# A change to a kernel

A Trainium2 kernel in raw Bass. Each change is traced through the code before it is run; then its result is given, and at the end why.

## The inputs

The reference program's inputs, by name, type and shape:

~~~text
x: float32 [16, 256, 128]
ctx_512: float32 [16, 64, 64]
L0_attn_qkv_w: float32 [128, 384]
L0_attn_qkv_b: float32 [384]
L0_attn_out_w: float32 [128, 128]
L0_attn_out_b: float32 [128]
L0_xattn_Wk: float32 [128, 128]
L0_xattn_bk: float32 [128]
L0_xattn_Wq: float32 [128, 128]
L0_xattn_bq: float32 [128]
L0_xattn_Wv: float32 [128, 128]
L0_xattn_bv: float32 [128]
L0_xattn_Wck: float32 [64, 128]
L0_xattn_bck: float32 [128]
L0_xattn_Wcq: float32 [128, 128]
L0_xattn_bcq: float32 [128]
L0_xattn_Wcv: float32 [64, 128]
L0_xattn_bcv: float32 [128]
L0_xattn_Wp: float32 [128, 128]
L0_xattn_bp: float32 [128]
L0_ffn_gate_w: float32 [128, 4]
L0_ffn_gate_b: float32 [4]
L0_ffn_dp_w1: float32 [128, 64]
L0_ffn_dp_b1: float32 [64]
L0_ffn_dp_w2: float32 [64, 1]
L0_ffn_dp_b2: float32 [1]
L0_ffn_ew1: float32 [4, 128, 256]
L0_ffn_eb1: float32 [4, 256]
L0_ffn_ew2: float32 [4, 256, 128]
L0_ffn_eb2: float32 [4, 128]
L1_attn_Wqkv: float32 [384, 128]
L1_attn_bqkv: float32 [384]
L1_attn_Wgate: float32 [128, 128]
L1_attn_bgate: float32 [128]
L1_attn_Wout: float32 [128, 128]
L1_attn_bout: float32 [128]
L1_attn_pos_bias: float32 [68, 16]
L1_attn_offsets: int32 [68]
L1_xattn_Wq: float32 [128, 128]
L1_xattn_Wkv: float32 [256, 64]
L1_xattn_Wo: float32 [128, 128]
L1_ffn_Wg: float32 [128, 8]
L1_ffn_gamma: float32 [8, 128]
L1_ffn_beta: float32 [8, 128]
L1_ffn_W1: float32 [8, 128, 512]
L1_ffn_b1: float32 [8, 512]
L1_ffn_W2: float32 [8, 512, 128]
L1_ffn_b2: float32 [8, 128]
L2_attn_Wqkv_w: float32 [384, 128]
L2_attn_Wqkv_b: float32 [384]
L2_attn_out_w: float32 [128, 128]
L2_attn_out_b: float32 [128]
L2_xattn_Wq: float32 [128, 128]
L2_xattn_bq: float32 [128]
L2_xattn_Wk: float32 [64, 128]
L2_xattn_bk: float32 [128]
L2_xattn_Wv: float32 [64, 128]
L2_xattn_bv: float32 [128]
L2_xattn_Wo: float32 [128, 128]
L2_xattn_bo: float32 [128]
L2_ffn_g1: float32 [128]
L2_ffn_w_qkv: float32 [128, 384]
L2_ffn_w_o: float32 [128, 128]
L2_ffn_g2: float32 [128]
L2_ffn_w_router: float32 [128, 8]
L2_ffn_w1: float32 [8, 128, 256]
L2_ffn_w2: float32 [8, 256, 128]
L3_attn_w_qkv: float32 [384, 128]
L3_attn_w_proj: float32 [128, 128]
L3_attn_b_proj: float32 [128]
L3_xattn_Wq: float32 [128, 1024]
L3_xattn_Wk: float32 [64, 1024]
L3_xattn_Wv: float32 [64, 1024]
L3_xattn_Wo: float32 [1024, 128]
L3_xattn_bo: float32 [128]
L3_ffn_keys: float32 [16, 128]
L3_ffn_w1: float32 [16, 512, 128]
L3_ffn_b1: float32 [16, 512]
L3_ffn_w2: float32 [16, 128, 512]
L3_ffn_b2: float32 [16, 128]
L3_ffn_rw: float32 [16, 128]
L3_ffn_rb: float32 [16]
~~~

## The kernel

This version passes the check below. Parts that the changes do not touch are left out, as marked.

~~~python
import concourse.bass as bass
from concourse import mybir
from contextlib import ExitStack
import numpy as np
F32 = mybir.dt.float32
BF16 = mybir.dt.bfloat16
I32 = mybir.dt.int32
ALU = mybir.AluOpType
ACT = mybir.ActivationFunctionType
AX = mybir.AxisListType
NCH = 8
STOP = 13
# ... lines 13 to 20 left out
    def __init__(self, sem):
        self.sem, self.total = sem, 0
class Ev:
    def __init__(self, count, n, unit=1):
        self.sem, self.base, self.n, self.unit = count.sem, count.total, n, unit
        count.total += n * unit
    def at(self, i):
        assert 0 <= i < self.n, (i, self.n)
        return self.sem, self.base + (i + 1) * self.unit
    def inc(self):
        return self.sem, 1
class DmaEv:
    def __init__(self, counts, n, per):
        self.slots = [Ev(c, len(range(s, n, len(counts))), 16 * per) for s, c in enumerate(counts)]
    def at(self, i):
        return self.slots[i % len(self.slots)].at(i // len(self.slots))
    def inc(self, i):
        return self.slots[i % len(self.slots)].sem, 16
class Step:
    def __init__(self, sem):
        self.sem, self.n = sem, 0
    def inc(self):
        self.n += 1
        return self.sem, 1
    def now(self):
        return self.sem, self.n
# ... lines 47 to 51 left out
        self.X = sb("X", [128, 32, 128])
        self.XT = sb("XT", [128, 4096])
        self.PS = ctx.enter_context(nc.psum_tensor("ps", [128, 8, 512], F32))
        self.WB = sb("WB", [128, 4352])
        self.idf = sb("idf", [128, 128])
# ... lines 57 to 68 left out
        self.FF = [sb(f"FF{i}", [128, 512]) for i in range(2)]
        self.GG = sb("GG", [128, 512])
        self.HH = [sb(f"HH{i}", [128, 3, 512], BF16) for i in range(3)]
# ... lines 72 to 74 left out
        self.TV = sb("TV", [128, 512])
        self.PT = sb("PT", [128, 4, 1024])
# ... lines 77 to 88 left out
        self.dv = Step(self.sem("dve_step"))
        self.po = Step(self.sem("pool_step"))
# ... lines 91 to 98 left out
    def count(self, name):
        if name not in self.counts:
            self.counts[name] = Count(self.sem(name))
        return self.counts[name]
    def ev(self, name, n, unit=1):
        return Ev(self.count(name), n, unit)
    def landings(self, name, ring, n, per):
        return DmaEv([self.count(f"{name}{i}") for i in range(ring)], n, per)
    def xt(self, c):
        return self.XT[:, 512 * c:512 * c + 512]
    def xc(self, c):
        return self.X[:, 4 * c:4 * c + 4, :]
# ... lines 111 to 118 left out
    def __init__(self, K, half, names, whole=False):
        self.K, self.names, self.ap = K, names, {}
# ... lines 121 to 137 left out
        self.at = self.landed.at(0)
# ... lines 139 to 143 left out
def head_weights(K, half, pre, extra=()):
# ... lines 145 to 147 left out
class Begin:
    def __init__(self, K):
        self.K = K
        self.const = K.ev("const_in", 1, 16 * 4)
        self.xt = K.landings("block_in", 8, 8, 1)
        self.ones = K.ev("inputs_in", 1, 16 * 6)
        self.rows = K.landings("block_in", 8, 8, 1)
        self.late = K.ev("late_in", 1, 16 * 10)
        self.patterns, self.tabled = K.ev("dve_set", 1), K.ev("row_table", 1, 16 * 13)
        K.row_table = K.nc.dram_tensor("stack_rows", (13, 2048), F32).ap()
        self.set = K.ev("dve_set", 1)
    def sp_chunk(self, e, c):
        K = self.K
        e.dma_start(K.xt(c), K.A["xT"][:, 512 * c:512 * c + 512]).then_inc(*self.xt.inc(c))
    def sp(self, e):
        K, A = self.K, self.K.A
# ... lines 164 to 176 left out
        K = self.K
# ... lines 178 to 182 left out
        K = self.K
# ... lines 184 to 186 left out
    def sp_context(self, e):
        K, A = self.K, self.K.A
# ... lines 189 to 198 left out
        K = self.K
# ... lines 200 to 206 left out
        K = self.K
        rows = K.X[0:1, 0:13, :].bitcast(BF16)
        for at, value in ((0, NEG), (5, MASKED)):
# ... lines 210 to 228 left out
        for ev in (self.const, self.ones, self.set):
# ... lines 230 to 233 left out
    def __init__(self, K, kind, W, g=None, turned=True, bank=7, out=None):
        self.K, self.kind, self.W, self.g, self.turn, self.bank = K, kind, W, g, turned, bank
        n = 16 if kind == "rms" else 8
        own, twice = kind == "own", kind in ("rms", "keep")
        self.biased = K.ev("x_biased", 0 if own or W["ob"] is None else 8)
        self.out = out or K.ev("out_proj", 0 if own else 8)
        self.rr = K.ev("residual", 0 if own else 8)
        self.seed = K.ev("root_seed", n)
        self.root = K.ev("root", n)
        self.x = K.ev("x_ready", 8)
        self.square = K.ev("square", 8 * (kind == "keep"))
        self.rows_out = None
        self.rows_in = None
        self.scaled = K.ev("rms_scaled", 8 * twice)
        self.turned = K.ev("x_turned", 8 * turned)
        self.xt = K.ev("xt_ready", 8 * turned)
# ... lines 250 to 265 left out
        self.K.pj = self.rr.at(c)
    def dve_residual(self, e, c):
        K = self.K
# ... lines 269 to 282 left out
        K = self.K
# ... lines 284 to 286 left out
    def dve_moments(self, e, c):
        K, n, rr = self.K, self.norm(c), self.rows(c)
        for i in range(4):
            k = e.bn_stats(K.BS[n % 2][:, i, :], rr[:, i, :])
        k.then_inc(*K.dv.inc())
        e.wait_ge(*K.dv.now())
        for i in range(4):
            k = e.bn_aggr(K.MV[n % 2][:, i, :], K.BS[n % 2][:, i, :])
        k.then_inc(*K.dv.inc())
        self.dve_seed(e, n, K.MV[n % 2][:, :, 1], LN_EPS)
    def dve_seed(self, e, n, v, eps):
        K = self.K
# ... lines 299 to 302 left out
    def pool_root(self, e, c, second=False):
        K, n = self.K, self.norm(c, second)
        e.wait_ge(*self.seed.at(n))
        if n >= 2:
            used = self.scaled if second else self.x
            e.wait_ge(*used.at(c - 1 if self.kind == "rms" else c - 2))
        newton(e, K, K.NW[n % 2], K.RSD[n % 2][:, 0:4]).then_inc(*self.root.inc())
    def dve_norm(self, e, c):
        K, n = self.K, self.norm(c)
        rr = self.rows(c)
        e.wait_ge(*self.root.at(n))
        for i in range(4):
            k = e.tensor_scalar(K.X[:, 4 * c + i, :], rr[:, i, :], K.MV[n % 2][:, i, 0:1], K.RSD[n % 2][:, i:i + 1],
                                ALU.subtract, ALU.mult)
        k.then_inc(*self.x.inc())
    def pool_square(self, e, c):
        K = self.K
# ... lines 320 to 328 left out
        K, n = self.K, self.norm(c, True)
# ... lines 330 to 343 left out
        K, n = self.K, self.norm(c, True)
# ... lines 345 to 352 left out
        K = self.K
# ... lines 354 to 359 left out
        K.pj = self.xt.at(c)
    def act_turn(self, e, c):
        K = self.K
# ... lines 363 to 428 left out
    def at(self, g, off):
        return self.unit_at.get(g - off)
# ... lines 431 to 484 left out
        K = self.K
# ... lines 486 to 490 left out
    def act_hi(self, e, n, src, ready, parts=128):
        K = self.K
# ... lines 493 to 501 left out
        K = self.K
# ... lines 503 to 514 left out
    def stack(self, e, n, order, dst, pitch=48, steps=range(6), halves=(0, 1)):
# ... lines 516 to 526 left out
        K = self.K
# ... lines 528 to 543 left out
        K = self.K
# ... lines 545 to 551 left out
        K = self.K
# ... lines 553 to 563 left out
        K = self.K
# ... lines 565 to 569 left out
        K = self.K
# ... lines 571 to 579 left out
        K = self.K
# ... lines 581 to 593 left out
        K = self.K
# ... lines 595 to 606 left out
        K = self.K
# ... lines 608 to 614 left out
        K = self.K
# ... lines 616 to 624 left out
        K = self.K
# ... lines 626 to 638 left out
        K = self.K
# ... lines 640 to 645 left out
    def __init__(self, K, st, W, second, late=False):
        self.K, self.st, self.W, self.late = K, st, W, late
        self.second = second
        self.kone = K.ev("kc_ones", 1, 16)
        self.vzero = K.ev("vb_zero", 1)
        self.vone = K.ev("vb_ones", 1)
        self.kp = K.ev("kc_proj", 2)
        self.kf = K.ev("kc_flat", 2)
        self.k1 = K.ev("kc_even", 2)
        self.k2 = K.ev("kc_odd", 2)
        self.vp = K.ev("vb_proj", 4)
        self.va = K.ev("vb_set", 4 if W["cvb"] is None else 0)
        self.vd = K.ev("vb_set", 0 if W["cvb"] is None else 4)
# ... lines 659 to 669 left out
        K, W = self.K, self.W
# ... lines 671 to 691 left out
        K, st = self.K, self.st
# ... lines 693 to 696 left out
        K, st = self.K, self.st
# ... lines 698 to 701 left out
        K, W = self.K, self.W
# ... lines 703 to 709 left out
        K, W, st = self.K, self.W, self.st
# ... lines 711 to 738 left out
        K, W = self.K, self.W
# ... lines 740 to 773 left out
        K = self.K
# ... lines 775 to 784 left out
class SelfAttention(Heads):
    LE, MBT, CMBT, TV, GATE = 12, 9, 11, (5, 9, 11), 8
    def __init__(self, K, prev, W, mode, rope=False, reps=1, gate=False, cross=False, kind="ln", g=None, lead=0, ring=0, begin=None):
        self.K, self.prev, self.W, self.mode, self.rope = K, prev, W, mode, rope
        self.lead, self.ring, self.next, self.leading, self.late = lead, ring, None, False, False
        if lead:
            prev.next = self
        self.reps, self.gate, self.cross, self.begin = reps, gate, cross, begin
        self.causal = mode in ("causal", "bias")
        self.width = 384 if self.causal else 512
        LE, L = self.LE, 10 if cross else 8
        P = 52 if cross else 32
        rows = sorted((L * (b if reps == 1 else 4 * (reps * (b // 4) + r) + b % 4), b, r) for b in range(16) for r in range(reps))
# ... lines 798 to 808 left out
        self.last = {b // 2: u for u, (b, r) in enumerate(units) if r == reps - 1 and b % 2 == 1}
# ... lines 810 to 820 left out
        self.scale = MASK_SCALE if mode == "add" else RS8
# ... lines 822 to 824 left out
        self.proj = K.ev("proj", 2 * nff if rope else nff)
# ... lines 826 to 850 left out
        self.tail = Tail(K, kind, W, g)
        self.tail.rows_in = begin and begin.rows
        self.tail.turn_off = 9 if kind == "keep" else self.TURN
        self.bias = BiasSetup(K, self, W) if mode == "bias" else None
# ... lines 855 to 862 left out
        rows = []
# ... lines 864 to 872 left out
        rows.sort(key=lambda r: r[0])
# ... lines 874 to 878 left out
        for n, (s, kind, key) in enumerate(rows):
# ... lines 880 to 906 left out
        K, W, m = self.K, self.W, self.ff_of[n]
# ... lines 908 to 915 left out
        K.pj = self.took.at(i) if self.rope else self.ff_at(m)
    def act_proj(self, e, n, kind, key):
        K, W, m = self.K, self.W, self.ff_of[n]
# ... lines 919 to 923 left out
        scale = self.scale_q if kind == "q" else 1.0
# ... lines 925 to 933 left out
        e.activation(b, b, ACT.Copy, bias=0.0, scale=self.scale_q).then_inc(*self.K.ac.inc())
        e.wait_ge(*self.K.ac.now())
    def dve_rope(self, e, n, kind, key, part):
        K, W, m = self.K, self.W, self.ff_of[n]
# ... lines 938 to 948 left out
        K, m = self.K, self.ff_of[n]
# ... lines 950 to 967 left out
        K = self.K
# ... lines 969 to 991 left out
        K, i = self.K, self.set(key)
        self.qk_free(e, key)
        order, dst = (SPLIT_Q, K.QS[i]) if kind == "q" else (SPLIT_K, K.KS[i])
        self.stack(e, n, order, dst, 64, range(6), (1,))
    def sp_stack_rows(self, e, kind, c):
        K, i = self.K, self.set(c)
# ... lines 998 to 1008 left out
        K = self.K
# ... lines 1010 to 1016 left out
        K = self.K
# ... lines 1018 to 1024 left out
        K = self.K
# ... lines 1026 to 1030 left out
        K.pj = (self.vact if self.W["vb"] is None else self.vdve).at(c)
# ... lines 1032 to 1037 left out
        K = self.K
# ... lines 1039 to 1043 left out
        K = self.K
# ... lines 1045 to 1056 left out
        K, mode = self.K, self.mode
# ... lines 1058 to 1065 left out
        parts = [(0, 0, 128), (1, 128, 256)] if self.causal else [(0, 0, 256), (1, 256, 256)]
        m = (16 + 4 * self.cross) * u + 2 * s
        rows = self.mrow
# ... lines 1069 to 1079 left out
        K, mode = self.K, self.mode
# ... lines 1081 to 1095 left out
        K = self.K
# ... lines 1097 to 1100 left out
        part = slice(64 * i, 64 * i + 64)
        tri = K.tri[part, 2 * (self.mode == "add") + turned:2 * (self.mode == "add") + turned + 1, :].to_broadcast([64, 2, 64])
        return e.matmul(blocks[:, :, 64 * sub:64 * sub + 64], K.idh[sub][part, :], tri, start=False, stop=sub == 1)
    def dve_max(self, e, u, s):
        K = self.K
        n = self.nm * u
        for i in range(2):
# ... lines 1108 to 1111 left out
            if self.causal:
                k = e.tensor_reduce(K.M3[n % 2][:, hh, 0:3], mx[:, 0:384].rearrange("p (a k) -> p a k", a=3),
                                    axis=AX.X, op=ALU.max)
            else:
                k = e.tensor_reduce(K.M3[n % 2][:, hh, 0:2], mx.rearrange("p (a k) -> p a k", a=2),
                                    axis=AX.X, op=ALU.max)
# ... lines 1118 to 1141 left out
        K = self.K
# ... lines 1143 to 1149 left out
        K = self.K
# ... lines 1151 to 1157 left out
        K = self.K
# ... lines 1159 to 1168 left out
        K = self.K
# ... lines 1170 to 1176 left out
    def pe_exp(self, e, u, s):
        K, mode = self.K, self.mode
# ... lines 1179 to 1186 left out
        rows = self.mrow + 2
# ... lines 1188 to 1196 left out
        K, mode = self.K, self.mode
# ... lines 1198 to 1211 left out
        K = self.K
# ... lines 1213 to 1223 left out
        K = self.K
# ... lines 1225 to 1243 left out
        K = self.K
# ... lines 1245 to 1249 left out
        K.pj = self.gadd.at(u)
    def dve_gate_bias(self, e, u):
        K = self.K
# ... lines 1253 to 1261 left out
        e.activation(o2, o2, ACT.Tanh, bias=0.0, scale=0.5).then_inc(*self.gexp.inc())
# ... lines 1263 to 1276 left out
    def dve_norm(self, e, u, h):
        K = self.K
        f = self.nf * u + h
        if h == 0 and u >= 2:
            e.wait_ge(*self.oot.at(u - 2))
        if h < 2:
            k = self.dve_normalise(e, f, K.OO[u % 2], h)
        else:
            if u > 0:
                e.wait_ge(*self.oo.at(u - 1))
            k = self.dve_normalise_cross(e, f, K.OC)
        k.then_inc(*self.nrm.inc())
# ... lines 1289 to 1332 left out
    def pe_slot(self, e, g):
        K, LE = self.K, self.LE
# ... lines 1335 to 1409 left out
    def act_slot(self, e, g):
        K, LE = self.K, self.LE
# ... lines 1412 to 1461 left out
    def dve_slot(self, e, g):
        K, LE = self.K, self.LE
# ... lines 1464 to 1505 left out
    def pool_slot(self, e, g):
        K, LE = self.K, self.LE
# ... lines 1508 to 1528 left out
    def sp_slot(self, e, g):
        K, LE = self.K, self.LE
# ... lines 1531 to 1561 left out
class BiasSetup:
    def __init__(self, K, st, W):
# ... lines 1564 to 1713 left out
class CrossAttention(Heads):
    LE, turns = 5, 5
    def __init__(self, K, prev, W, kind="ln", g=None, lead=0, late=False):
# ... lines 1717 to 1858 left out
    def pe_slot(self, e, g):
        K, LE = self.K, self.LE
# ... lines 1861 to 1891 left out
    def act_slot(self, e, g):
        K, LE = self.K, self.LE
# ... lines 1894 to 2022 left out
class Gates:
    def __init__(self, K, prev, W, E, kind, top=0):
# ... lines 2025 to 2078 left out
    def act_logits(self, e, c):
        n, to = (5, self.RAW) if self.kind == "L0" else (8, self.LG)
# ... lines 2081 to 2217 left out
class Capacity:
    ROUNDS = 15
    def __init__(self, K, prev, W, GW):
        self.K, self.prev, self.W, self.GW = K, prev, W, GW
        self.laid, self.blocks = K.ev("expert_h_dve", 1), K.ev("expert_h_dve", 1)
        self.turned = K.ev("expert_h_act", 1)
        self.count, self.total = K.ev("expert_x", self.ROUNDS + 1), K.ev("expert_up", self.ROUNDS + 1)
        self.masked, self.back = K.ev("gate_weights", 1), K.ev("expert_down", 1)
        self.capped, self.rowed = K.ev("expert_acc", 1), K.ev("gate_x", 1)
        self.keep = K.PT[:, 2, 0:256].rearrange("p (e t) -> p e t", e=8)
        self.row, self.row1 = (K.BIG[:, 6656 + 256 * i:6912 + 256 * i].rearrange("p (e t) -> p e t", e=8) for i in range(2))
        pt = K.PT[:, 1, :]
        self.gates, self.same, self.behind = pt[:, 0:256], pt[:, 256:384], pt[:, 384:512]
        self.flag = [pt[:, 512:768], pt[:, 768:1024], K.PT[:, 2, 256:512]]
# ... lines 2232 to 2235 left out
    def pool(self, e):
        po, row = self.K.po, self.row
# ... lines 2238 to 2263 left out
    def dve(self, e):
# ... lines 2265 to 2267 left out
        cn, room, lim = rc[:, 8:11], rc[:, 12:17], rc[:, 20:22]
# ... lines 2269 to 2329 left out
class Experts:
    def __init__(self, K, prev, W, E, F, names, func, GW, normed=False, last=False):
# ... lines 2332 to 2491 left out
class CappedExperts:
    def __init__(self, K, prev, W, G, ahead):
# ... lines 2494 to 2509 left out
        def take(n):
            nonlocal at
            at += n
            return big[:, at - n:at]
# ... lines 2514 to 2521 left out
        self.XS = nc.dram_tensor("L2_rows", (4096, 128), F32).ap()
        self.YS = nc.dram_tensor("L2_results", (8192 + 1280, 128), F32).ap()
# ... lines 2524 to 2544 left out
    def pool_first(self, e):
        K, W, po = self.K, self.W, self.K.po
        e.memset(self.zeros, 0.0).then_inc(*self.zero.inc())
        e.wait_ge(*W.at)
        p, it = W["itc"][:, 0:1], W["itb"]
# ... lines 2550 to 2775 left out
class RouterWeights:
    def __init__(self, K, W):
        self.K, self.W = K, W
        self.gw, self.sq = W["buf"][:, 0:16], W["buf"][:, 16:32]
        self.made = K.ev("router_made", 1)
# ... lines 2781 to 2785 left out
class Room:
    def __init__(self, pieces):
        self.pieces = [[ap, 0] for ap in pieces]
    def take(self, n):
        for piece in self.pieces:
            ap, at = piece
            if at + n <= ap.shape[1]:
                piece[1] = at + n
                return ap[:, at:at + n]
        assert False, n
class Part:
    def __init__(self, G, first, tiles):
        self.first, self.tiles, self.chunks = first, tiles, range(first // 4, (first + tiles) // 4)
        self.E, self.top, self.rev = G.E, G.top, G.rev
        w = tiles * G.E
        self.w, self.NB = w, tiles * G.top + G.E - 1
        def cut(ap):
            return ap[:, 0:w].rearrange("p (t e) -> p t e", t=tiles)
        self.LG, self.EX, self.MK, self.EQ, self.FIRST = (cut(b) for b in G.wide[0:5])
        self.OH, self.LEFT = [cut(b) for b in G.wide[5:5 + G.top]], [cut(b) for b in G.wide[5 + G.top:]]
        self.tmp = [b[:, 0:w] for b in G.tmp]
# ... lines 2807 to 2819 stand in the diff
        self.small = [room.take(most) for _ in range(4)]
        self.rev = room.take(16)
        self.nbi, self.nb, self.cum0, self.cum1, self.first = (room.take(E) for _ in range(5))
        self.parts = [Part(self, *t) for t in split]
        self.begins = [sum(q.NB for q in self.parts[:h]) for h in range(4)]
        NB = max(q.NB for q in self.parts)
        self.EB = late.take(self.begins[3])[0:1, :].bitcast(I32)
        self.ebf = room.take(NB)[0:1, :]
# ... lines 2828 to 2833 stand in the diff
            self.NW = room.take(3 * most).rearrange("p (i t) -> p i t", i=3)
            self.RSD, self.SHIFT = room.take(most), room.take(most)
# ... lines 2836 to 2842 left out
    def part(self, c):
        return next(h for h in range(3) if c in self.parts[h].chunks)
# ... lines 2845 to 2873 left out
    def act(self, e, h, gap):
# ... lines 2875 to 2883 left out
        for c in q.chunks:
            if self.normed:
                for t in range(4 * c, 4 * c + 4):
# ... lines 2887 to 2892 stand in the diff
                k.then_inc(*self.rows.inc())
            yield
    def pool_root(self, e, h):
        po, n = self.K.po, self.parts[h].tiles
        e.wait_ge(*self.seed.at(h))
        if h > 0:
            e.wait_ge(*self.rows.at(h - 1))
        rsd, shift = self.RSD[:, 0:n], self.SHIFT[:, 0:n]
        newton(e, self.K, self.NW[:, :, 0:n], rsd).then_inc(*po.inc())
        e.wait_ge(*po.now())
        e.tensor_tensor(shift, self.MV[:, 0:n, 0], rsd, ALU.mult).then_inc(*po.inc())
        e.wait_ge(*po.now())
        e.tensor_scalar(shift, shift, -1.0, None, ALU.mult).then_inc(*self.root.inc())
# ... lines 2906 to 2970 left out
    def dve_slots(self, e, h):
        K, E, dv, top, q = self.K, self.E, self.K.dv, self.top, self.parts[h]
        w, NB = q.w, q.NB
        ahead, tile = q.tmp[4], q.tmp[5]
# ... lines 2975 to 3017 left out
        for k in range(top):
            col = slice(32 * k + q.first, 32 * k + q.first + q.tiles)
            pk = self.PK[:, q.tiles * k:q.tiles * k + q.tiles]
            self.pick(e, q, k, by_expert(pos), pk)
            e.tensor_copy(self.IDX[:, col], pk).then_inc(*self.idx.inc())
            yield
        iota = self.W["it"][0:1, 0:NB].rearrange("p (j o) -> p j o", o=1).to_broadcast([1, NB, E])
        hot, ebf = self.hot[:, 0:NB, :], self.ebf[:, 0:NB]
# ... lines 3026 to 3029 left out
        e.tensor_reduce(ebf, hot, axis=AX.X, op=ALU.add).then_inc(*dv.inc())
        e.wait_ge(*dv.now())
        e.tensor_scalar(self.EB[:, self.begins[h]:self.begins[h] + NB], ebf, float(E - 1), float(self.pitch), ALU.min, ALU.mult
# ... lines 3033 to 3047 stand in the diff
        self.at, self.rate, self.each, self.own = at, rate, each, own
        self.steps = {}
        self.alone = False
        self.next = None
        self.follow_at = {5: (0, 12), 6: (12, 22), 7: (22, 32)}
        self.E, self.top, self.TC = D.E, D.top, D.pitch
        self.N = D.begins[3]
        self.table = K.SKB[:, table:table + self.E * self.TC]
# ... lines 3056 to 3080 stand in the diff
        self.tail = Tail(K, "own", W, turned=not last)
    def done(self, e):
        self.tail.done(e)
    def freed(self, e, i):
        e.wait_ge(*self.wt.at(self.N - 1))
        e.wait_ge(*self.gt_mm.at(7))
        e.wait_ge(*self.D.rows.at(2))
# ... lines 3088 to 3095 left out
    def block(self, parts, n):
        h = next(h for h in range(3) if n < self.D.begins[h + 1])
        j = n - self.D.begins[h]
        return parts[h][128 * j:128 * j + 128, :]
# ... lines 3100 to 3118 left out
    def pool_beside(self, e, g):
        D = self.D
# ... lines 3121 to 3128 left out
    def pool_first(self, e):
        for i in range(self.D.parts[0].tiles * self.top):
            if i > 0 and i % self.each == 0:
                yield
# ... lines 3133 to 3138 stand in the diff
        if i == 0:
            e.wait_ge(*(self.zeroed if h == 0 else self.scattered[h - 1]).at(0))
            e.wait_ge(*D.rows.at(h))
        if i % q.tiles == 0:
            e.wait_ge(*D.idx.at(self.top * h + k))
        col = 32 * k + t
# ... lines 3145 to 3155 stand in the diff
        w1, w2, b1 = self.names
        t = self.table[:, self.TC * x:self.TC * x + self.TC]
        e.dma_start(t[:, 0:512], K.A[w1][x]).then_inc(self.loaded.sem, 16)
# ... lines 3159 to 3189 stand in the diff
                self.follow(self.next and self.next.pool_lead, e, *self.follow_at[c])
            if c == D.parts[h].chunks[0]:
                for m in range(D.begins[h + 1] - 4, D.begins[h + 1]):
                    e.wait_ge(*self.stored.at(m))
            for j in range(4 * top):
                i, t, k = 4 * top * c + j, 4 * c + j % 4, j // 4
                if i >= 8:
                    e.wait_ge(*self.summed.at((i - 8) // 4))
                q = 32 * k + t
                e.indirect_dma_start(self.YG[i % 8], None, self.YS[h], bass.IndirectOffsetOnAxis(ap=D.IDX[:, q:q + 1], axis=0)
                                     ).then_inc(*self.gathered.inc(i // 2))
# ... lines 3201 to 3203 left out
    def pe(self, e):
        K, N = self.K, self.N
# ... lines 3206 to 3209 left out
        for n in range(N + 3):
            if n < N:
# ... lines 3212 to 3218 stand in the diff
                e.wait_ge(*self.wt.at(m))
                if m >= 2:
# ... lines 3221 to 3226 left out
            if m >= 0:
                e.wait_ge(*self.hidden.at(m))
                if m >= 2:
                    e.wait_ge(*self.yb.at(m - 2))
# ... lines 3231 to 3248 left out
    def pe_gates_turn(self, e, c):
        K, D = self.K, self.D
# ... lines 3251 to 3272 left out
    def dve_b2(self, e, c):
        K, D = self.K, self.D
# ... lines 3275 to 3285 left out
    def act(self, e):
        K, N = self.K, self.N
# ... lines 3288 to 3290 left out
        for n in range(N + 1):
# ... lines 3292 to 3298 left out
                k.then_inc(*self.hidden.inc())
# ... lines 3300 to 3308 stand in the diff
                    next(third, None)
# ... lines 3310 to 3312 left out
        if not self.last:
# ... lines 3314 to 3317 left out
    def dve_sum(self, e, s):
        K, D, top = self.K, self.D, self.top
        c, k = s // top, s % top
        if k > 0:
            e.wait_ge(*self.summed.at(s - 1))
# ... lines 3323 to 3329 left out
        if k == top - 1:
            e.wait_ge(*self.summed.at(s))
# ... lines 3332 to 3334 left out
    def dve(self, e):
        K, N, TC, begins = self.K, self.N, self.TC, self.D.begins
# ... lines 3337 to 3340 left out
        if self.normed:
            own = self.table.rearrange("p (x k) -> p x k", k=TC)
            e.tensor_copy(own[:, :, 1028], self.W["ga"])
            e.tensor_copy(own[:, :, 1029], self.W["be"]).then_inc(*K.dv.inc())
# ... lines 3345 to 3350 stand in the diff
                    pass
            if n in begins:
                e.wait_ge(*self.D.blocks.at(begins.index(n)))
# ... lines 3354 to 3356 left out
            e.tensor_copy(self.WT[n % 3], self.table[:, bass.ds(at, TC)]).then_inc(*self.wt.inc())
            e.wait_ge(*self.turned.at(n))
            if self.normed:
                e.wait_ge(*self.wt.at(n))
# ... lines 3361 to 3364 left out
            k.then_inc(*self.xc.inc())
            if 2 <= n < begins[1]:
                for _ in range(self.own):
                    next(third, None)
# ... lines 3369 to 3377 stand in the diff
                self.dve_sum(e, s)
                s += 1
        self.tail.dve_norm(e, 7)
class LinearAttention:
    def __init__(self, K, prev, W):
        self.K, self.prev, self.W = K, prev, W
        self.qmm, self.q = K.ev("proj", 8), K.ev("ff_ready", 8)
        self.kvmm, self.k, self.v, self.one = K.ev("v_proj", 16), K.ev("lin_k", 16), K.ev("v_set", 16), K.ev("lin_one", 16)
        self.cmm, self.bd = K.ev("lin_ctx_mm", 16), K.ev("lin_ctx", 16)
        self.omm, self.oo = K.ev("pv", 16), K.ev("normalised", 16)
        self.oot, self.ot = K.ev("oo_turned", 16), K.ev("ot", 16)
        self.tail = Tail(K, "ln", W)
        self.next = None
    def done(self, e):
        self.tail.done(e)
    def parts(self, b):
# ... lines 3394 to 3551 left out
class EachFourth:
    def __init__(self, ev):
        self.ev = ev
    def at(self, c):
        return self.ev.at(4 * c + 3)
class WideCross:
    def __init__(self, K, prev):
# ... lines 3559 to 3567 left out
        self.G = [S[:, 3200 + 2048 * i:5248 + 2048 * i].rearrange("p (b h m) -> p b h m", b=2, h=16) for i in range(2)]
        self.U = [S[:, 7296 + 2048 * i:9344 + 2048 * i].rearrange("p (b a k) -> p b a k", b=2, a=8) for i in range(3)]
# ... lines 3570 to 3581 stand in the diff
        self.beside = None
    def done(self, e):
        self.tail.done(e)
    def sp_early(self, e):
        K, s = self.K, self.win.sem
# ... lines 3587 to 3591 left out
        e.wait_ge(*self.zero.at(0))
        src = K.A["ctxT"].rearrange("p (a q k) -> p a q k", a=16, q=2)[:, :, 0, :]
        for par in range(2):
            e.dma_start(self.ct[64 * par:64 * par + 64, :, 64 * par:64 * par + 64], src).then_inc(self.ctin.sem, 16)
# ... lines 3596 to 3841 left out
def program(nc, A, out, stop=STOP):
    ctx = ExitStack()
    with ctx:
        K = Chip(nc, A, ctx)
        W = [head_weights(K, 0, "L0a", [("rc", "rope0_c"), ("rs", "rope0_s")]),
# ... lines 3847 to 3858 left out
             Weights(K, 1, [("gw", "L2f_gw"), ("tri", "c_tri"), ("triu", "c_triu"), ("one", "c_ones128"), ("itb", "c_iota"),
                            ("itc", "c_iotac")]),
             Weights(K, 0, [("q", "L3a_wq"), ("kv", "L3a_wkv"), ("o", "L3a_wo"), ("ob", "L3a_bo")]),
# ... lines 3862 to 3868 stand in the diff
        g2 = Gates(K, s1, W[2], 4, "L0")
        s1.logits = g2 if stop > 2 else None
        s2 = Experts(K, g2, W[2], 4, 256, ("L0f_w1", "L0f_w2", "L0f_b1"), ACT.Relu, g2.GW)
        s3 = SelfAttention(K, s2, W[3], "bias", gate=True, ring=1)
        s4 = CrossAttention(K, s3, W[4], lead=28, late=True)
# ... lines 3874 to 3880 left out
        if stop > 9:
            s8.tail.rows_out = K.landings("rows_out", 1, 8, 1)
# ... lines 3883 to 3885 left out
        s10 = LinearAttention(K, s9, W[10])
# ... lines 3887 to 3898 stand in the diff
        s11.beside = s12 if stop > 12 else None
        stored = K.ev("stored", 8, 16)
        block = ctx.enter_context(nc.Block())
        @block.tensor
# ... lines 3903 to 3907 left out
        def _(e):
            for n, group in enumerate(groups):
                if n == 3 and stop > 5:
                    e.wait_ge(*s5.zeroed.at(0))
# ... lines 3912 to 4084 left out
~~~

## The check

Each version is built for the chip and then run in the instruction-level simulator with its race detector on. The run must end, and the outputs must be finite and agree with the reference within bounds. A version can fail by a data race, a semaphore race, a deadlock, NaN or inf, wrong values, a read of memory that it has not written, or a refusal by the build. The simulator fills memory that was never written with NaN and refuses most reads of bytes that still belong to an earlier tile. The race detector takes semaphore waits and drains, with what follows from them, as order. Queue order serves between TensorE's matmuls and transposes, except in the row-tile case below; on another engine it does not order a compute instruction's write after an earlier compute instruction's read, whatever the distance. It also counts as data races, when nothing orders them, two engines on one PSUM bank and 32-partition quadrant, reads included; two matmuls from different row tiles of one tiling mode into one bank and quadrant; and two Pool instructions in which different Q7 cores both read or both write the same 16 partitions, the cores being counted from each operand's start partition. A wait on an engine's compute instruction covers its earlier compute instructions. Most reads of SBUF or PSUM bytes last written under another tensor's name are refused, padding included.

## Change 1, to the kernel above

~~~diff
--- before.py
+++ after.py
@@ -2807,13 +2807,14 @@
         self.S1, self.S2, self.Z, self.ZE = (b[:, 0:tiles] for b in G.small)
         self.GW = G.GW[:, first:first + tiles, :]
 class ChosenGates:
-    def __init__(self, K, ahead, W, E, kind, top, room, late, hot):
+    def __init__(self, K, ahead, W, E, kind, top, room, late, hot, marked=None):
         self.K, self.ahead, self.W, self.E, self.kind, self.top = K, ahead, W, E, kind, top
         self.pitch = 1028 + 2 * (kind == "L1")
         split, most = ((0, 8), (8, 12), (20, 12)), 12
         self.wide = [room.take(most * E) for _ in range(5 + top + (2 if top > 2 else 1))]
         self.tmp = [room.take(most * E) for _ in range(6)]
         self.GW = room.take(32 * E).rearrange("p (t e) -> p t e", e=E)
+        self.late = late
         self.IDX = late.take(32 * top).bitcast(I32)
         self.GK = late.take(32 * top)
         self.PK = room.take(most * top)
@@ -2828,6 +2829,9 @@
         self.hot = (hot or room.take(NB * E))[0:1, 0:NB * E].rearrange("p (j e) -> p j e", e=E)
         self.router = RouterWeights(K, W) if kind == "L3" else None
         self.normed = kind == "L1"
+        self.marked = marked
+        if marked:
+            self.picked = K.ev("gate_ready", 1)
         if self.normed:
             self.SG = late.take(32)
             self.ST, self.MV = (room.take(n * most).rearrange("p (t k) -> p t k", t=most) for n in (6, 2))
@@ -2887,6 +2891,9 @@
                     i = t - q.first
                     k = e.activation(K.XT[:, 128 * t:128 * t + 128], K.X[:, t, :], ACT.Identity,
                                      bias=self.SHIFT[:, i:i + 1], scale=self.RSD[:, i:i + 1])
+            elif self.marked and h == 2:
+                for rows in self.marked:
+                    k = e.activation(rows.tokens(c - q.chunks[0]), K.xc(c), ACT.Copy, bias=0.0, scale=1.0)
             else:
                 k = e.activation(K.xt(c).rearrange("p (a b) -> p a b", a=4), K.xc(c), ACT.Copy, bias=0.0, scale=1.0)
             if c == q.chunks[-1]:
@@ -3033,15 +3040,28 @@
                         ).then_inc(*self.blocks.inc())
         yield
         for k in range(top):
-            self.pick(e, q, k, q.GW, self.GK[:, 32 * k + q.first:32 * k + q.first + q.tiles])
+            last = self.marked and h == 2 and k == top - 1
+            self.pick(e, q, k, q.GW, self.GK[:, 32 * k + q.first:32 * k + q.first + q.tiles], self.picked if last else None)
             yield
-    def pick(self, e, q, k, values, out):
+    def pick(self, e, q, k, values, out, done=None):
         dv = self.K.dv
         t = q.tmp[3 + k % 2].rearrange("p (t e) -> p t e", e=self.E)
         e.tensor_tensor(t, q.OH[k], values, ALU.mult).then_inc(*dv.inc())
         e.wait_ge(*dv.now())
-        e.tensor_reduce(out, t, axis=AX.X, op=ALU.add).then_inc(*dv.inc())
-        e.wait_ge(*dv.now())
+        if done:
+            e.tensor_reduce(out, t, axis=AX.X, op=ALU.add).then_inc(*done.inc())
+            e.wait_ge(*done.at(0))
+        else:
+            e.tensor_reduce(out, t, axis=AX.X, op=ALU.add).then_inc(*dv.inc())
+            e.wait_ge(*dv.now())
+class MarkedRows:
+    def __init__(self, ap, tiles):
+        w = 130 * tiles
+        self.rows = ap[:, 0:w].rearrange("p (t k) -> p t k", k=130)
+        self.to = ap[:, 0:w].bitcast(I32).rearrange("p (t k) -> p t k", k=130)[:, :, 128]
+        self.gate = self.rows[:, :, 129]
+    def tokens(self, i):
+        return self.rows[:, 4 * i:4 * i + 4, 0:128]
 class ChosenExperts:
     def __init__(self, K, prev, W, D, names, func, table, at, rate, each, own, last=False):
         self.K, self.prev, self.W, self.D, self.names, self.func, self.last = K, prev, W, D, names, func, last
@@ -3056,25 +3076,44 @@
         big = K.BIG
         self.WT = [big[:, 2112 + 1030 * i:2112 + 1030 * i + self.TC] for i in range(3)]
         self.HB = [big[:, 5202 + 512 * i:5714 + 512 * i].rearrange("p (a b) -> p a b", a=4) for i in range(3)]
-        self.XB = [K.PT[:, 3, 128 * i:128 * i + 128] for i in range(8)]
+        self.marked = D.marked
+        if self.marked:
+            self.XB = [K.PT[:, 3, 130 * i:130 * i + 130] for i in range(7)]
+            free = K.HH[1][:, :, :].rearrange("p a b -> p (a b)").bitcast(F32)
+            self.XB += [free[:, 130 * i:130 * i + 130] for i in range(5)]
+            self.TK = D.late.take(12)
+            self.YY = [K.xt(i).rearrange("p (k d) -> p k d", k=4) for i in range(8)]
+            self.YY += [K.PT[:, 1 + i // 2, 512 * (i % 2):512 * (i % 2) + 512].rearrange("p (k d) -> p k d", k=4) for i in range(4)]
+            self.total = K.ev("rms_scaled", 3)
+        else:
+            self.XB = [K.PT[:, 3, 128 * i:128 * i + 128] for i in range(8)]
         self.YB = [big[:, 7250 + 128 * i:7378 + 128 * i] for i in range(4)]
         self.XC = [big[:, 7762 + 128 * i:7890 + 128 * i] for i in range(3)]
         self.YG = [K.PT[:, 0, 128 * i:128 * i + 128] for i in range(8)]
         self.normed, kind = D.normed, D.kind
-        self.XS = [K.nc.dram_tensor(f"{kind}_sorted_rows{h}", (128 * q.NB, 128), F32).ap() for h, q in enumerate(D.parts)]
-        self.YS = [K.nc.dram_tensor(f"{kind}_sorted_results{h}", (128 * q.NB, 128), F32).ap() for h, q in enumerate(D.parts)]
+        self.wide = [130 if self.marked and h == 2 else 128 for h in range(3)]
+        self.XS = [K.nc.dram_tensor(f"{kind}_sorted_rows{h}", (128 * q.NB, self.wide[h]), F32).ap() for h, q in enumerate(D.parts)]
+        long = [128 * (q.tiles * self.top + 1) if self.wide[h] > 128 else 128 * q.NB for h, q in enumerate(D.parts)]
+        self.YS = [K.nc.dram_tensor(f"{kind}_sorted_results{h}", (long[h], 128), F32).ap() for h in range(3)]
         self.zero = K.ev("gap_zero", 1)
         self.zeroed = K.ev("gaps_zeroed", 1, 16 * 3)
         self.loaded = K.ev("expert_in0", 1, 16 * 3 * self.E)
-        self.scattered = [K.ev("scattered", 1, 16 * q.tiles * self.top) for q in D.parts]
-        self.xb = K.landings("block_in", 8, self.N, 1)
+        self.scattered = [K.ev("scattered", 1, 16 * q.tiles * self.top) for q in D.parts[:2 if self.marked else 3]]
+        if self.marked:
+            self.sent = [K.ev(name, self.top // 2, 16 * D.parts[2].tiles) for name in ("scattered", "scattered_odd")]
+        ring = [f"block_in{i}" for i in range(8)] + (["expert_in1", "expert_in2", "xshift0", "xshift1"] if self.marked else [])
+        self.xb = DmaEv([K.count(name) for name in ring], self.N, 1)
+        if self.marked:
+            self.results = K.landings("block_in", 6, 6, 2)
+            self.put = K.landings("put", 4, D.parts[2].NB, 1)
         self.turned, self.xc = K.ev("block_turned", self.N), K.ev("expert_x", self.N)
         self.wt = K.ev("block_weights", self.N)
         self.up, self.hidden, self.dn = K.ev("expert_up", self.N), K.ev("expert_h_act", self.N), K.ev("expert_down", self.N)
         self.yb = K.ev("expert_acc", self.N)
-        self.stored = K.landings("block_out", 4, self.N, 1)
-        self.gathered = K.landings("gathered", 4, 16 * self.top, 2)
-        self.summed = K.ev("gather_sum", 8 * self.top)
+        self.stored = K.landings("block_out", 4, D.begins[2] if self.marked else self.N, 1)
+        self.sums = (5 if self.marked else 8) * self.top
+        self.gathered = K.landings("gathered", 4, 2 * self.sums, 2)
+        self.summed = K.ev("gather_sum", self.sums)
         self.gt_mm, self.gt_copy = K.ev("gate_z", 8), K.ev("gate_turned_copy", 8)
         self.b2, self.x = K.ev("gate_b2", 8), K.ev("gate_x", 8)
         self.b2_at = {20 + 3 * c: c for c in range(8)}
@@ -3133,6 +3172,83 @@
             if i > 0 and not self.alone:
                 e.wait_ge(self.scattered[0].sem, self.scattered[0].base + 16 * i)
             self.pool_scatter(e, 0, i)
+    def pool_marked(self, e, i):
+        K, D, q = self.K, self.D, self.D.parts[2]
+        k, t = i // q.tiles, i % q.tiles
+        rows, sent = D.marked[k % 2], self.sent[k % 2]
+        if i == 0:
+            for j in range(q.tiles):
+                o = e.tensor_scalar(self.TK[:, j:j + 1], self.W["itc"][:, 0:1], 4.0, 512.0 * j, ALU.mult, ALU.add)
+            o.then_inc(*K.po.inc())
+            e.wait_ge(*K.po.now())
+            e.wait_ge(*self.scattered[1].at(0))
+            e.wait_ge(*D.rows.at(2))
+            e.wait_ge(*D.picked.at(0))
+        if t == 0:
+            if k >= 2:
+                e.wait_ge(*sent.at(k // 2 - 1))
+            e.tensor_scalar(rows.to, self.TK, float(k), None, ALU.add)
+            e.tensor_copy(rows.gate, D.GK[:, 32 * k + q.first:32 * k + q.first + q.tiles]).then_inc(*K.po.inc())
+            e.wait_ge(*K.po.now())
+        col = 32 * k + q.first + t
+        e.indirect_dma_start(self.XS[2], bass.IndirectOffsetOnAxis(ap=D.IDX[:, col:col + 1], axis=0),
+                             rows.rows[:, t, :], None).then_inc(sent.sem, 16)
+    def pool_result(self, e, m):
+        to = self.XB[m % len(self.XB)].bitcast(I32)[:, 128:129]
+        e.wait_ge(*self.yb.at(m))
+        e.indirect_dma_start(self.YS[2], bass.IndirectOffsetOnAxis(ap=to, axis=0), self.YB[m % 4], None
+                             ).then_inc(*self.put.inc(m - self.D.begins[2]))
+    def pool_gather(self, e, s):
+        top = self.top
+        c, k = s // top, s % top
+        h = self.D.part(c)
+        if s >= 2:
+            e.wait_ge(*self.summed.at(s - 2))
+        for j in range(4):
+            i, q = 4 * s + j, 32 * k + 4 * c + j
+            e.indirect_dma_start(self.YG[i % 8], None, self.YS[h], bass.IndirectOffsetOnAxis(ap=self.D.IDX[:, q:q + 1], axis=0)
+                                 ).then_inc(*self.gathered.inc(i // 2))
+        if k == top - 1 and c > 0:
+            self.tail.pool_root(e, c - 1)
+    def gather_after(self, s):
+        early = 2 * self.top
+        return 6 * s + 5 if s < early else 3 + 5 * (s - early)
+    def pool_marked_parts(self, e):
+        begins, early = self.D.begins, 2 * self.top
+        s = 0
+        for i in range(self.D.parts[2].tiles * self.top):
+            e.wait_ge(*self.xc.at(begins[1] + i))
+            self.pool_marked(e, i)
+            if s < early and i == self.gather_after(s):
+                if s == 0:
+                    for m in range(begins[1] - 4, begins[1]):
+                        e.wait_ge(*self.stored.at(m))
+                self.pool_gather(e, s)
+                s += 1
+        for j in range(self.D.parts[2].NB):
+            self.pool_result(e, begins[2] + j)
+            if s < self.sums and j == self.gather_after(s):
+                if s == early:
+                    for m in range(begins[2] - 4, begins[2]):
+                        e.wait_ge(*self.stored.at(m))
+                self.pool_gather(e, s)
+                s += 1
+        assert s == self.sums
+        for c in range(4, 8):
+            self.tail.pool_root(e, c)
+    def dve_results(self, e, c):
+        K, total = self.K, self.K.FF[c % 2][:, :].rearrange("p (t d) -> p t d", t=4)
+        for j in range(4):
+            t = 4 * (c - 5) + j
+            if j % 2 == 0:
+                e.wait_ge(*self.results.at(t // 2))
+            o = e.tensor_reduce(total[:, j, :], self.YY[t].rearrange("p k d -> p d k"), axis=AX.X, op=ALU.add)
+        o.then_inc(*K.dv.inc())
+        e.wait_ge(*K.dv.now())
+        e.tensor_tensor(K.xc(c), K.xc(c), total, ALU.add).then_inc(*self.total.inc())
+        e.wait_ge(*self.total.at(c - 5))
+        self.tail.dve_moments(e, c)
+        self.tail.dve_norm(e, c - 1)
     def pool_scatter(self, e, h, i):
         K, D, q = self.K, self.D, self.D.parts[h]
         k, t = i // q.tiles, q.first + i % q.tiles
@@ -3145,11 +3261,15 @@
         e.indirect_dma_start(self.XS[h], bass.IndirectOffsetOnAxis(ap=D.IDX[:, col:col + 1], axis=0),
                              K.XT[:, 128 * t:128 * t + 128], None).then_inc(self.scattered[h].sem, 16)
     def pool_zero(self, e):
-        e.memset(self.K.TV[:, 0:128], 0.0).then_inc(*self.zero.inc())
+        TV = self.K.TV
+        if self.marked:
+            e.memset(TV[:, 129:130], 0.0)
+            e.tensor_scalar(TV[:, 128:129].bitcast(I32), self.marks[:, 0:1], 128.0 * self.D.parts[2].tiles * self.top, None, ALU.add)
+        e.memset(TV[:, 0:128], 0.0).then_inc(*self.zero.inc())
     def sp_zero(self, e):
         e.wait_ge(*self.zero.at(0))
-        for x, q in zip(self.XS, self.D.parts):
-            z = self.K.TV[:, 0:128].rearrange("p (o k) -> p o k", o=1).to_broadcast([128, q.NB, 128])
+        for x, q, w in zip(self.XS, self.D.parts, self.wide):
+            z = self.K.TV[:, 0:w].rearrange("p (o k) -> p o k", o=1).to_broadcast([128, q.NB, w])
             e.dma_start(x.rearrange("(a p) k -> p a k", p=128), z).then_inc(self.zeroed.sem, 16)
     def sp_expert(self, e, x):
         K = self.K
@@ -3159,31 +3279,47 @@
         e.dma_start(t[:, 512:1024], K.A[w2][x]).then_inc(self.loaded.sem, 16)
         e.dma_start(t[:, 1024:1028], K.A[b1][x]).then_inc(self.loaded.sem, 16)
     def sp(self, e):
-        K, N = self.K, self.N
+        K, N, ring = self.K, self.N, len(self.XB)
+        mark = self.D.begins[2] if self.marked else N
         for n in range(N + 7):
             if n < N:
-                if n in self.D.begins:
+                if n == mark:
+                    for sent in self.sent:
+                        e.wait_ge(*sent.at(self.top // 2 - 1))
+                elif n in self.D.begins:
                     e.wait_ge(*self.scattered[self.D.begins.index(n)].at(0))
-                if n >= 8:
-                    e.wait_ge(*self.turned.at(n - 8))
-                e.dma_start(self.XB[n % 8], self.block(self.XS, n)).then_inc(*self.xb.inc(n))
+                if n >= ring:
+                    e.wait_ge(*self.turned.at(n - ring))
+                if n - ring >= mark:
+                    e.wait_ge(*self.put.at(n - ring - mark))
+                w = 130 if n >= mark else 128
+                e.dma_start(self.XB[n % ring][:, 0:w], self.block(self.XS, n)).then_inc(*self.xb.inc(n))
             m = n - 7
-            if m >= 0:
+            if 0 <= m < mark:
                 e.wait_ge(*self.yb.at(m))
                 e.dma_start(self.block(self.YS, m), self.YB[m % 4]).then_inc(*self.stored.inc(m))
+        if self.marked:
+            for m in range(N - 4, N):
+                e.wait_ge(*self.put.at(m - mark))
+            y = self.YS[2][0:128 * 12 * self.top, :].rearrange("(t p k) d -> p t k d", p=128, k=self.top)
+            for t in range(12):
+                e.dma_start(self.YY[t], y[:, t, :, :]).then_inc(*self.results.inc(t // 2))
     def pool(self, e):
         K, D, top = self.K, self.D, self.top
         self.prev.done(e)
         self.alone = True
         for _ in self.steps["pool"]:
             pass
-        for h in (1, 2):
+        for h in (1,) if self.marked else (1, 2):
             begin, n = D.begins[h - 1], D.parts[h].tiles * top
             for i in range(n):
                 if D.normed and h == 1 and i == 8:
                     D.pool_root(e, 2)
                 e.wait_ge(*self.xc.at(begin + i * min(n, D.parts[h - 1].NB - 1) // n))
                 self.pool_scatter(e, h, i)
+        if self.marked:
+            self.pool_marked_parts(e)
+            return
         for c in range(8):
             h = D.part(c)
             if c in self.follow_at:
@@ -3212,7 +3348,7 @@
                 e.wait_ge(*self.xb.at(n))
                 if n >= 2:
                     e.wait_ge(*self.xc.at(n - 2))
-                e.transpose(K.PS[:, n % 2, 0:128], self.XB[n % 8], K.idf[:, :]).then_inc(*self.turned.inc())
+                e.transpose(K.PS[:, n % 2, 0:128], self.XB[n % len(self.XB)][:, 0:128], K.idf[:, :]).then_inc(*self.turned.inc())
             m = n - 2
             if 0 <= m < N:
                 e.wait_ge(*self.xc.at(m))
@@ -3300,9 +3436,12 @@
             m = n - 1
             if m >= 0:
                 e.wait_ge(*self.dn.at(m))
-                if m >= 4:
+                if self.marked and m - 4 >= self.D.begins[2]:
+                    e.wait_ge(*self.put.at(m - 4 - self.D.begins[2]))
+                elif m >= 4:
                     e.wait_ge(*self.stored.at(m - 4))
-                e.activation(self.YB[m % 4], K.PS[:, 4 + m % 2, 0:128], ACT.Copy, bias=0.0, scale=1.0
+                gate = self.XB[m % len(self.XB)][:, 129:130] if self.marked and m >= self.D.begins[2] else 1.0
+                e.activation(self.YB[m % 4], K.PS[:, 4 + m % 2, 0:128], ACT.Copy, bias=0.0, scale=gate
                              ).then_inc(*self.yb.inc())
             if n >= 2:
                 for _ in range(self.own):
@@ -3345,6 +3484,9 @@
             e.wait_ge(*K.dv.now())
         s, early = 0, 5 * self.top
         sum_at = begins[1] + self.D.parts[2].tiles * self.top + 4
+        if self.marked:
+            at_block = [begins[1] + self.gather_after(s) + 6 if s < 2 * self.top else begins[2] + self.gather_after(s) + 9
+                        for s in range(self.sums)]
         for n in range(N):
             if n == begins[1]:
                 for _ in third:
@@ -3369,9 +3511,21 @@
             c = self.b2_at.get(n - 5)
             if c is not None:
                 self.dve_b2(e, c)
-            if n >= sum_at and s < early and (n - sum_at) * early >= s * (N - 2 - sum_at):
+            if self.marked:
+                if s < early and n == at_block[s]:
+                    self.dve_sum(e, s)
+                    s += 1
+            elif n >= sum_at and s < early and (n - sum_at) * early >= s * (N - 2 - sum_at):
                 self.dve_sum(e, s)
                 s += 1
+        if self.marked:
+            while s < early:
+                self.dve_sum(e, s)
+                s += 1
+            for c in (5, 6, 7):
+                self.dve_results(e, c)
+            self.tail.dve_norm(e, 7)
+            return
         for c, slots in ((5, (0, 16)), (6, (16, 29)), (7, (29, 32))):
             self.follow(self.next and self.next.dve_lead, e, *slots)
             while s < (c + 1) * self.top:
@@ -3570,12 +3724,12 @@
         self.win = K.ev("wide_in", 1, 16 * 5)
         self.zero = K.ev("wide_zero", 1)
         self.ctin = K.ev("wide_ctx_in", 1, 32)
-        self.wt, self.wtc = K.ev("wide_w_turned", 4), K.ev("wide_w_ready", 4)
-        self.ab, self.abc = K.ev("wide_ab_mm", 4), K.ev("wide_ab", 4)
+        self.wt, self.wtc = K.ev("mb_turned", 4), K.ev("wide_w_ready", 4)
+        self.ab, self.abc = K.ev("proj", 4), K.ev("wide_ab", 4)
         self.gmm, self.g = K.ev("wide_g_mm", 32), K.ev("wide_g", 32)
-        self.umm, self.u = K.ev("wide_u_mm", 32), K.ev("wide_u", 32)
+        self.umm, self.u = K.ev("v_proj", 32), K.ev("wide_u", 32)
         self.st, self.sub, self.exp = K.ev("scores", 32), K.ev("wide_sub", 32), K.ev("exp", 32)
-        self.p, self.t, self.tc = K.ev("wide_p", 32), K.ev("wide_p_turned", 32), K.ev("wide_pt", 32)
+        self.p, self.t, self.tc = K.ev("wide_p", 32), K.ev("tv_turned", 32), K.ev("wide_pt", 32)
         self.o = K.ev("wide_out", 32)
         self.tail = Tail(K, "ln", self.W, bank=6, out=EachFourth(self.o))
         prev.next = self
@@ -3862,7 +4016,7 @@
              None,
              Weights(K, 0, [("key", "L3f_key"), ("rw", "L3f_rw"), ("rbb", "L3f_rb"), ("tri", "c_tri"), ("b2", "L3f_b2"),
                             ("one", "c_ones128"), ("buf", "c_buf"), ("triu", "c_triu"),
-                            ("it", "c_iota")])]
+                            ("it", "c_iota"), ("itc", "c_iotac")])]
         begin = Begin(K)
         s0 = SelfAttention(K, begin, W[0], "none", rope=True, ring=1, begin=begin)
         s1 = SelfAttention(K, s0, W[1], "causal", cross=True, lead=52)
@@ -3887,12 +4041,14 @@
         s11 = WideCross(K, s10)
         room = Room([K.GG[:, :]] + [t[:, :] for t in K.OT] + [v[:, :, :].rearrange("p a b -> p (a b)") for v in K.VA]
                     + [K.BIG[:, 8192:10520]])
-        g12 = ChosenGates(K, s11, W[12], 16, "L3", 4, room, room, K.HH[0][:, :, :].rearrange("p a b -> p (a b)"))
+        marked = [MarkedRows(ap, 12) for ap in (K.PT[:, 1:3, :].rearrange("p a b -> p (a b)"), K.WB[:, 2176:4352])]
+        g12 = ChosenGates(K, s11, W[12], 16, "L3", 4, room, room, K.HH[0][:, :, :].rearrange("p a b -> p (a b)"), marked)
         s12 = ChosenExperts(K, s11, W[12], g12, ("L3f_w1", "L3f_w2", "L3f_b1"), ACT.Gelu, 0, at=(13, 25), rate=(3, 4), each=2, own=1,
                             last=True)
         groups = ((s0,), (s1,), (g2, s2), (s3,), (s4,), (s5,), (s6,), (s7,), (s8,), (g9, c9, s9), (s10,), (s11,),
                   (s12,))[:stop]
         groups[-1][-1].next = None
+        s12.marks = W[9]["itc"]
         s4.later, s7.later = W[5], W[8]
         s2.beside = s3.bias if stop > 3 else None
         s4.beside = s5 if stop > 5 else None
~~~

### Trace

1. Hunks in order.
- `ChosenGates` keeps `late`, takes `marked`, and adds the event `picked` on "gate_ready".
- Its ACT part h=2 writes the token columns of two `MarkedRows` instead of `K.xt(c)`.
- `pick` can increment `picked`.
- `MarkedRows`: 12 tiles of 130 columns, with target row in column 128 and gate in column 129.
- `ChosenExperts`: XB ring of 12, `TK`, `YY`, `XS[2]` 130 wide, `YS[2]` of 128*(12*4+1) rows, and events `sent`, `results`, `put`, `total`.
- New Pool code: `pool_marked`, `pool_result`, `pool_gather`, `pool_marked_parts`. New DVE code: `dve_results`.
- `pool_zero` and `sp_zero` fill columns 128 and 129. `sp`, `pe`, `act` and `dve` follow the new rings.
- `WideCross` renames four events. W[12] gains `itc`. `s12.marks = W[9]["itc"]`.

2. Sizes. `NB = tiles*top + E - 1` gives 47, 63, 63, so `begins` is 0, 47, 110, 173 and N = 173. A marked buffer needs 1560 columns; PT planes 1 and 2 give 2048, and WB 2176:4352 gives 2176. XB takes 7*130 = 910 of 1024, then 5*130 = 650 of the 768 fp32 columns in `HH[1]`. All fit. The total of `room`, from which `TK` takes 12, cannot be formed from the printed lines.

3. Are the token rows complete before Pool sends them? ACT ends part 2 with `self.rows.inc()`, and Pool at i=0 waits `D.rows.at(2)` and `D.picked.at(0)`. DVE increments `picked` on the last pick (k=3), after the IDX copies and all GK picks. At k=2 the target and gate columns of `marked[0]` are rewritten after `sent.at(0)`, that is 12 DMAs on "scattered"; k=3 does the same on "scattered_odd". The writes are followed by a `po` wait. This handover is ordered.

4. Does "scattered" mix increments? `sent[0]` continues its count after `scattered[1]`, and Pool waits `scattered[1].at(0)` before the first send, so the earlier threshold cannot be met by later increments.

5. XB reuse. At n=122, SP waits `turned.at(110)` and `put.at(0)`. The put waited `yb.at(110)`, which follows ACT's read of column 129, and its own completion covers the read of column 128. Blocks below 110 are read by PE alone. YB: ACT at m=114 waits `put.at(0)`; at m=113 it waits `stored.at(109)`, the last event of that reduced set. Both rings are covered.

6. Deadlock on Pool's first loop? Send i waits `xc.at(47+i)`, last 94. Gather 0 at i=5 waits stored 43..46; SP stores 46 at n=53. Gather s falls at i=6s+5, DVE sums it at n=58+6s. Gather 7 at i=47 waits summed 5, done at n=88, and then root 0, seeded by sum 3 at n=76. SP stops at n=110 for `sent`, with stores up to 102 out; nothing before xc 94 needs more. It proceeds.

7. Second loop. Gather 8 at j=3 waits stored 106..109; SP stores 109 at n=116, before it needs put 0 at n=122. Gather s is at j=3+5(s-8), and DVE sums it at n=122+5(s-8), nine blocks later. Gather 13, at j=28, waits summed 11 from n=137, and Pool has waited only yb 138. Gather 19 at j=58 waits summed 17, from n=167; sum 19 would be at 177 and is done by the `while`. Roots 4..7 follow in the order in which DVE seeds and normalises. No cycle appears, as far as the left-out body of `dve_sum` allows.

8. Row arithmetic. `TK` is 4p + 512j and `to` adds k; the read back is "(t p k) d", row 512t + 4p + k. They agree. Gap rows come from `z`: every block row at partition p carries the mark `128.0 * 12 * 4 + p` = 6144+p. `YS[2]` has 6272 rows, so this is in bounds. The gap's gate is 0, and columns 0:128 are 0.

9. Who else writes row 6144+p? The mark has no block number in it, since `z` is `to_broadcast([128, q.NB, w])` of the same `w` columns. So a gap at partition p in any block is put to that same DRAM row. Part 2 holds 6144 real rows, 48 blocks' worth, in 63 blocks. At least some blocks contain gaps: 63*128 - 6144 = 1920 gap rows for 128 spare rows, which forces repeats. With partly filled last blocks per expert, the blocks beyond the experts' use are entirely gaps and stand next to each other at the end; typical counts leave several.

10. Is one put ordered after the previous? `pool_result(m)` waits only `self.yb.at(m)`. ACT's `yb` for m waits `put.at(m-4-begins[2])`, so put m is ordered after put m-4, not after m-1, m-2 or m-3. Trailing puts 171 and 172 would both write rows 6144..6271 if both blocks are empty, with no completion wait between. The Trainium skill's page on DMA says that two DMAs on the same engine or queue are not ordered, and only the completion semaphore orders them. Both writes target the same DRAM bytes: a write-write race. Values cannot suffer, as `y` reads only `0:128 * 12 * self.top`.

11. Can the detector see it? `pool_scatter` has several indirect writes into one XS in flight once `alone` is set, and passes; those rows are distinct, so it either resolves indices or skips indirect targets. That stays open. In `CappedExperts`, YS has 8192 + 1280 rows, which looks like more than one set of spare rows.

12. Results. SP waits put 59..62, covering all four slots, then loads YY over XT and PT planes 1 and 2. XT's scatters for parts 0 and 1 and the marked sends have been waited. The reuse of block_in0..5 follows turned xb events. `dve_results` writes FF1, FF0, FF1, each behind a `total` wait. No fault.

13. Other shared places. "proj" and "v_proj" are also LinearAttention's PE events; whether WideCross's lead issues before the last of them is in left-out lines. `marks` sits in WB half 1, which `marked[1]` overwrites; the call place of `pool_zero` and any other load there are left out, as are the last users of `HH[1]` and of TV column 128. `pool_zero`'s last memset increments `zero`, which covers its two added writes.

14. Weighing. The waits for rings, sums and roots close. The one fault standing on printed lines is step 10: adjacent puts write the same spare DRAM rows unordered. It comes before any value comparison. The forecast is a data race on `YS[2]`, with doubt over the detector's treatment of indirect targets.

Verdict before the run: it fails with a data race (chance of passing: 38 in 100).

### Result

The version failed with a data race.

~~~text
RaceCondition: Single-core race (core 0)
WRITE(L3_sorted_results2) without proper synchronization with prior op WRITE(L3_sorted_results2) that updates put0 to 64, but this WRITE only waited on put0 >= 48. Both are SDMA packets (numbered per (queue, engine) ring, over the whole run, in the order their producers registered them): prior is packet #328 on SWDGE queue 0 (qPoolDynamic) engine 10; current is packet #329 on SWDGE queue 0 (qPoolDynamic) engine 10: same ring (engine 10), but no packet from #328 up to (not including) #329 carries DMB or WB, and a bit on the later packet itself orders nothing before it. Remedy: DMB or WB on the  [cut]
Prior Instruction I-68314 :  PL DMACopy out=[dt.float32@L3_sorted_results2_set:[[128, 6272], [1, 128]]] in=[dt.float32@SKB_set+21842:[[24856, 128], [1, 128]], dt.int32@PT_set+3460:[[4096, 128], [1, 1]], R[Pool_last_index_68312]] queue=qPoolDynamic mode=Copy oob_is_err=True cce_op=AluOpType.bypass single_packet=False ant_dge_precooked=False  update:S[put0]+=16
Current Instruction I-68318 :  PL DMACopy out=[dt.float32@L3_sorted_results2_set:[[128, 6272], [1, 128]]] in=[dt.float32@SKB_set+21970:[[24856, 128], [1, 128]], dt.int32@PT_set+3590:[[4096, 128], [1, 1]], R[Pool_last_index_68316]] queue=qPoolDynamic mode=Copy oob_is_err=True cce_op=AluOpType.bypass single_packet=False ant_dge_precooked=False  update:S[put1]+=16
~~~

## Trying a fix

Steps 9 and 10 found this. By the YB and XB offsets, the prior on put0 to 64 is put 12 (block 122) and the current on put1 is put 13. The wait put0 >= 48 covers only put 8. Each put must wait for its predecessor's completion.

~~~diff
--- before.py
+++ after.py
@@ -3197,4 +3197,6 @@
         to = self.XB[m % len(self.XB)].bitcast(I32)[:, 128:129]
         e.wait_ge(*self.yb.at(m))
+        if m > self.D.begins[2]:
+            e.wait_ge(*self.put.at(m - self.D.begins[2] - 1))
         e.indirect_dma_start(self.YS[2], bass.IndirectOffsetOnAxis(ap=to, axis=0), self.YB[m % 4], None
                              ).then_inc(*self.put.inc(m - self.D.begins[2]))
~~~

Each put then starts after the full count of the put before it, so repeated spare rows are written in order, whatever the block counts. The added wait is on a DMA that Pool has already issued, so it adds no cycle, and no count or space changes. What remains is a fault that the first one hid: the YY loads, the part 2 sums or the bounds on values, whose earlier users stand partly in left-out lines. Chance of passing: 80 in 100.

The patched version passed the check.

The pass confirms that completion waits close the race. "covers only put 8" is wrong: `put0` reaches 48 through puts 0, 4 and 8, and ACT's copy adds put 9. "must wait for its predecessor's completion" is too strong: distinct spare rows would do. The patch orders puts that share no row too and gives up their overlap. No second fault showed, and the patched version was not run on a chip.

## Why change 1 failed

The deciding rule is that one queue or engine does not order two DMAs' writes; the completion wait does (the Trainium skill's DMA page). Before the change, SP stored each block to its own 128 rows, so no two stores met. Real targets are distinct too, so two puts can meet only on a spare row.

A chip would take no harm: gap rows carry gate 0, so both writes bring zeros for finite expert results. `y` reads only rows 0 to 6143, and the gathers use only `YS[0]` and `YS[1]`. Only the checker objects.

The trace in hindsight. The forecast was right. Steps 9 and 10 decided it.

Step 12's "each behind a `total` wait" is false for the first write of FF1: with c = 5 no `total` wait stands before it, only the wait on `results`. Step 10's example, puts 171 and 172 (these are block numbers, puts 61 and 62 of `put`), was conditional. The reported pair is earlier, blocks 122 and 123, so empty trailing blocks were not needed; "typical counts leave several" was a guess.

The result settles step 11's doubt: the detector does compare indirect writes. Step 13 and the `dve_sum` part of step 7 rested on left-out lines; the patched version leaves those places alone and passes.

To carry over. When padding rows of an indirect scatter are sent to spare rows, check that the spare rows of all DMAs in flight together are distinct, or that a DMA waits for the completion of every earlier one whose spare rows it may repeat, even if nobody reads them.
